# Layer-normalised deformable attention, GELU MLP and a Hartley-domain MLP

A Trainium2 kernel in raw Bass, and a series of changes to it. Each change is traced through the code, then its result is given.

The kernel handles four 16 x 16 images as eight tiles of 128 tokens, two tiles to a batch, with every engine programmed by hand inside one `nc.Block()`. The vector engine, Pool and the scalar engine normalise the tokens. The tensor engine then forms the query image, a strided depthwise convolution for the offsets, the sampled keys and values, and attention with its row maximum subtracted, followed by a GELU MLP and a two-layer MLP on transformed frequencies. Matmuls write eight PSUM banks that are reused under several names, and constants and weights arrive in SBUF by transfers with their own semaphores. Only named semaphores order the engines: each wait must be met by a count that implies that the awaited tile, chunk or transfer is complete.

## The inputs

The reference program's inputs, by name, type and shape:

~~~text
x: float32 [4, 16, 16, 128]
L0_conv_ln_g: float32 [128]
L0_conv_ln_b: float32 [128]
L0_conv_wq: float32 [128, 128]
L0_conv_bq: float32 [128]
L0_conv_wv: float32 [128, 128]
L0_conv_bv: float32 [128]
L0_conv_dw_w: float32 [128, 1, 7, 7]
L0_conv_dw_b: float32 [128]
L0_conv_pw_w: float32 [2, 128, 1, 1]
L0_conv_mq_w: float32 [128, 128]
L0_conv_mq_b: float32 [128]
L0_conv_mk_w: float32 [128, 128]
L0_conv_mk_b: float32 [128]
L0_conv_mv_w: float32 [128, 128]
L0_conv_mv_b: float32 [128]
L0_conv_mo_w: float32 [128, 128]
L0_conv_mo_b: float32 [128]
L0_conv_mlp_w: float32 [128, 128]
L0_conv_mlp_b: float32 [128]
L1_conv_w1: float32 [2, 8, 16, 16]
L1_conv_b1: float32 [2, 8, 16]
L1_conv_w2: float32 [2, 8, 16, 16]
L1_conv_b2: float32 [2, 8, 16]
~~~

## The kernel

This version passes the check below. Parts that the changes do not touch are left out, as marked.

~~~python
from contextlib import ExitStack
import numpy as np
import concourse.bass as bass
from concourse import mybir
ALU = mybir.AluOpType
ACT = mybir.ActivationFunctionType
F32 = mybir.dt.float32
F32R = mybir.dt.float32r
AX_X = mybir.AxisListType.X
B, H, W, C = 4, 16, 16, 128
P = 128
HEADS, HD = 8, 16
KS, PAD, R = 7, 3, 2
HG = H // R
KEYS = HG * HG
TILES = B * 2
EPS = 1e-5
SPARSITY = 0.01
COORD = 4.0 * 0.5 * (W - 1)
def tile_tokens(par):
    return [(2 * h2 + par, 2 * w2 + half) for half in range(2) for h2 in range(8) for w2 in range(8)]
def frequency_pairs(par):
    first, fixed, second, seen = [], [], [], set()
    for h in range(par, H, 2):
        for v in range(W):
            a, b = (h, v), ((-h) % H, (-v) % W)
            if a in seen:
                continue
            seen |= {a, b}
            if a == b:
                fixed.append(a)
            else:
                first.append(a)
                second.append(b)
    return first, fixed, second
PAIRS = [len(frequency_pairs(par)[0]) for par in range(2)]
FIXED = [len(frequency_pairs(par)[1]) for par in range(2)]
SUMS = max(n + f for n, f in zip(PAIRS, FIXED))
CONST_W = {"ident": P, "center": P, "dist": 2 * KEYS, "lower": 1, "vmask": P, "rowsum": 32, "block": 8, "half": 8,
           "wsd": 4 * SUMS, "winv": 2 * P, "cas": P}
CONST = {}
_at = 0
for _name, _w in CONST_W.items():
    CONST[_name] = (_at, _at + _w)
    _at += _w
CONST_N = _at
SOON_N = CONST["wsd"][0]
VECTORS = ["ln_g", "ln_b", "dw_b", "bq", "bv", "mq_b", "mk_b", "mv_b", "b2n", "mo_b", "b1k", "b1n",
           "b2k", "pw0", "pw1"]
VEC = {n: i for i, n in enumerate(VECTORS)}
PH, CG = R * R, P // (R * R)
SHIFTS = [(a, b) for a in (0, -1, 1, -2) for b in (0, -1, 1, -2)]
CHUNK = 4
VEC0 = P + CG + 2 * PH
EARLY_N = VEC0 + len(VECTORS)
TAPS_N = len(SHIFTS) * PH + CG
WEIGHTS = ["wqT", "mq", "wvT", "mk", "mv", "moT", "mlp"]
LATE = {n: (i * P, (i + 1) * P) for i, n in enumerate(WEIGHTS)}
_at = len(WEIGHTS) * P
for _name in ("w1", "w2", "w2T"):
    LATE[_name] = (_at, _at + 32)
    _at += 32
LATE["mo"] = (_at, _at + P)
LATE_N = _at + P
ROWS = ["ln_g", "ln_b", "mlp_b"]
def constants():
    c = {}
    eye = np.eye(P)
    c["ident"] = eye
    def cas(n):
        t = np.arange(n)
        a = 2.0 * np.pi * (np.outer(t, t) % n) / n
        return np.cos(a) + np.sin(a)
    cw = cas(W)
    wsd, winv = np.zeros((P, 2, 2 * SUMS)), np.zeros((P, 2, P))
    for par in range(2):
        first, fixed, second = frequency_pairs(par)
        for row, (h, w) in enumerate(tile_tokens(par)):
            for n, (fh, fv) in enumerate(first + fixed):
                gh, gv = (-fh) % H, (-fv) % W
                s = cw[fv, w] * (fh == h) + cw[gv, w] * (gh == h)
                d = cw[fv, w] * (fh == h) - cw[gv, w] * (gh == h)
                wsd[row, par, n] = 0.5 * s
                if n < len(first):
                    wsd[row, par, len(first) + len(fixed) + n] = 0.5 * d
            for n, (fh, fv) in enumerate(first + fixed + second):
                winv[n, par, row] = cw[fv, w] * (fh == h) / (W * C)
    c["wsd"], c["winv"], c["cas"] = wsd, winv, cas(C)
    c["center"] = eye - 1.0 / C
    p = np.arange(P)[:, None]
    i, j = np.arange(KEYS)[None] // HG, np.arange(KEYS)[None] % HG
    dist = np.zeros((P, 2, KEYS))
    dist[:, 0] = (j + 1.5) * 0.5 * (W - 1) - p % W
    dist[:, 1] = (i + 1.5) * 0.5 * (W - 1) - p // W
    c["dist"] = dist
    c["lower"] = np.full((P, 1), -(H // 2))
    head = np.arange(P) // HD
# ... lines 98 to 103 left out
def picks():
    return np.kron(np.eye(HEADS), np.ones(KEYS)).astype(np.float32)
def reach(shift):
    first = max(0, -shift)
    return first, HG - abs(shift), first + shift
MIX_ORDER = [(0, 0, 0), (0, 0, 1), (1, 0, 0), (4, 1, 0), (4, 1, 1), (1, 0, 1), (0, 1, 0), (0, 1, 1),
             (2, 0, 0), (2, 0, 1), (1, 1, 0), (1, 1, 1), (3, 0, 0), (3, 0, 1), (2, 1, 0), (2, 1, 1),
             (3, 1, 0), (3, 1, 1)]
def build(nc, x_tok, x_chan, early, taps, late, rows, const, pick, out):
    with ExitStack() as ctx:
        def sb(name, shape, dt=F32):
            return ctx.enter_context(nc.sbuf_tensor(name, shape, dt))
        def sem(name):
            return ctx.enter_context(nc.semaphore(name))
# ... lines 118 to 194 left out
        bank = [ctx.enter_context(nc.psum_tensor(f"bank{i}", [P, 512], F32)) for i in range(8)]
# ... lines 196 to 204 left out
        def const_ap(name):
            return cs[:, CONST[name][0]:CONST[name][1]]
        def late_ap(name):
            return lw[:, LATE[name][0]:LATE[name][1]]
        def vec(name):
            i = VEC0 + VEC[name]
            return ew[:, i:i + 1]
# ... lines 212 to 245 left out
        s_ctps, s_ct, s_tps, s_rd, s_pm, s_o1, s_yps, s_yc, s_ys, s_ydps, s_yd, s_fps, s_fin = (
            [sem(f"s_{n}{par}") for par in range(2)]
            for n in ("ctps", "ct", "tps", "rd", "pm", "o1", "yps", "yc", "ys", "ydps", "yd", "fps", "fin"))
        def tap_chunk(engine, c):
            n = CHUNK * PH
            return engine.tensor_tensor(
                diag[:, CHUNK * c:CHUNK * c + CHUNK].rearrange("p m j n -> p (m j) n"),
                tw[:, n * c:n * c + n].unsqueeze(2).broadcast_to([P, n, CG]),
                tw[:, TAPS_N - CG:TAPS_N].unsqueeze(1).broadcast_to([P, n, CG]), ALU.mult)
        def halves(g, par):
            n = 2 * (PAIRS[par] + FIXED[par])
            o = mix_bank[g][par][:, 512 - 2 * n:512].rearrange("p (a b n) -> p a b n", a=2, b=2)
            return o[:, 0], o[:, 1]
        block = ctx.enter_context(nc.Block())
        @block.sync
        def _(sp):
            for b in range(B):
                sp.dma_start(xt[:, 2 * b:2 * b + 2, :], x_tok[:, 2 * b:2 * b + 2, :]).then_inc(d_x[b], 16)
            sp.dma_start(lw[:, 0:LATE_N], late).then_inc(d_late, 16)
            sp.dma_start(cs[:, 0:SOON_N], const[:, 0:SOON_N]).then_inc(d_const, 16)
            sp.dma_start(pk[:], pick).then_inc(d_pick, 16)
            sp.wait_ge(s_qimg, 2 * PH)
            sp.dma_start(cs[:, SOON_N:CONST_N], const[:, SOON_N:CONST_N]).then_inc(d_const2, 16)
            sp.dma_start(xc[:], x_chan).then_inc(d_xc, 16)
            for g in range(2):
# ... lines 271 to 276 left out
        def _(pool):
# ... lines 278 to 281 left out
            for b in range(B):
                pool.wait_ge(s_var, b + 1)
                pool.tensor_tensor(rstd[:, 2 * b:2 * b + 2], vareps[:, 2 * b:2 * b + 2], mhalf[:, 0:2],
                                   ALU.pow).then_inc(s_rstd, 1)
            pool.wait_ge(d_taps, 16)
            pool.wait_ge(s_xn1, 1)
            for c in range(2):
                tap_chunk(pool, c).then_inc(s_diag, 1)
            pool.wait_ge(s_rb, 1)
            pool.wait_ge(s_xn, 4)
            pool.tensor_tensor(xg[:, 0:4, :], xn[:, 0:4, :], rb[:, 0:1, :].broadcast_to([P, 4, C]),
                               ALU.mult).then_inc(s_xg, 1)
            pool.wait_ge(s_xg, 1)
            pool.tensor_tensor(xl[:, 0:4, :], xg[:, 0:4, :], rb[:, 1:2, :].broadcast_to([P, 4, C]),
# ... lines 296 to 299 left out
            pool.tensor_tensor(abpair[:, :, 0], w2pair[:, :, 0], w2pair[:, :, 1], ALU.add).then_inc(s_ab, 1)
            pool.tensor_tensor(abpair[:, :, 1], w2pair[:, :, 0], w2pair[:, :, 1], ALU.subtract).then_inc(s_ab, 1)
            pool.wait_ge(d_const, 16)
            w1pair = lw[:, LATE["w1"][0]:LATE["w1"][1]].rearrange("p (i n) -> p i n", i=2)
            pool.tensor_tensor(bd1[:], w1pair.unsqueeze(2).broadcast_to([C, 2, 8, 16]),
                               block8.unsqueeze(1).unsqueeze(3).broadcast_to([C, 2, 8, 16]), ALU.mult).then_inc(s_bd1, 1)
            pool.wait_ge(s_ab, 2)
            pool.tensor_tensor(abd[:], ab[:].unsqueeze(2).broadcast_to([C, 4, 8, 16]),
                               half8.unsqueeze(1).unsqueeze(3).broadcast_to([C, 4, 8, 16]), ALU.mult).then_inc(s_abd, 1)
            pool.wait_ge(s_abd, 1)
            pool.tensor_tensor(m1[:], ident, abd[:, 1].rearrange("p a n -> p (a n)"), ALU.add).then_inc(s_m1, 1)
            def low(dst, whole, high, done):
                pool.tensor_tensor(dst, whole, high.bitcast(F32), ALU.subtract).then_inc(done, 1)
            pool.wait_ge(s_wt, 2)
            pool.wait_ge(s_qh, 2)
            low(qlo[:, 0:2], qh[:, 0:2], qhr[:, 0:2], s_qlo)
            def keys(b):
                pool.tensor_tensor(kbd[:, b], ksb[:, b:b + 1, :].broadcast_to([C, HEADS, KEYS]),
                                   block8.unsqueeze(2).broadcast_to([C, HEADS, KEYS]), ALU.mult).then_inc(s_kbd, 1)
            def keys_low(b):
                pool.wait_ge(s_kbr, b)
                pool.wait_ge(s_kbd, b)
                low(klo[:, b], kbd[:, b], kbr[:, b], s_klo)
# ... lines 323 to 336 left out
                                   ALU.add).then_inc(s_xc, 1)
            pool.wait_ge(s_iw, 2)
            low(iw[:, 2 * C:3 * C], wmlp, iw[:, C:2 * C], s_iwl)
            for g, t in enumerate(tiles):
                pool.wait_ge(s_xch, g + 1)
                low(xcl[:, t, :], xc[:, t, :], xch[:, t, :], s_xcl)
            for b in range(B):
                pool.wait_ge(s_var2, b + 1)
                pool.tensor_tensor(rstd2[:, 2 * b:2 * b + 2], vareps2[:, 2 * b:2 * b + 2],
                                   mhalf[:, 0:2], ALU.pow).then_inc(s_rstd2, 1)
                if b < 2:
                    pool.wait_ge(s_rows, 1)
                    pool.wait_ge(s_um, 2 * b + 2)
                    pool.tensor_tensor(u[:, 2 * b:2 * b + 2, :], um[:, 2 * b:2 * b + 2, :],
                                       mlp_row[:].unsqueeze(1).broadcast_to([P, 2, C]), ALU.add).then_inc(s_u, 1)
        @block.scalar
        def _(act):
            act.dma_start(ew[:], early).then_inc(d_early, 16)
            act.dma_start(rr[:], rows).then_inc(d_rows, 16)
            act.dma_start(tw[:], taps).then_inc(d_taps, 16)
            act.wait_ge(s_spare, 1)
            act.activation(spare[:, 0:1], spare0[:, 0:1], ACT.Gelu)
            def normalise(b):
                act.wait_ge(s_nmr, b + 1)
                for i in (2 * b, 2 * b + 1)[b == B - 1:]:
                    act.activation(xn[:, i, :], xt[:, i, :], ACT.Identity, bias=nmr[:, i:i + 1],
                                   scale=rstd[:, i:i + 1]).then_inc(s_xn, 1)
            act.wait_ge(d_early, 16)
            for k in range(2):
                act.copy(pwb[:, k, :], vec(f"pw{k}").broadcast_to([C, P])).then_inc(s_pwb, 1)
            normalise(0)
            act.wait_ge(s_rbps, 1)
            act.copy(rb[:], ps_t[1][:, 0:3 * C].rearrange("p (a n) -> p a n", n=C)).then_inc(s_rb, 1)
            normalise(1)
            normalise(2)
            normalise(3)
            act.wait_ge(d_late, 16)
            act.activation(gmlp[:], late_ap("mlp"), ACT.Copy, scale=vec("ln_g")).then_inc(s_gmlp, 1)
            act.wait_ge(d_const, 16)
            act.copy(iw[:, 0:C], ident).then_inc(s_iw, 1)
            act.wait_ge(d_pick, 16)
            act.mul(negpick[:], pk[:], -1.0).then_inc(s_negid, 1)
            act.wait_ge(s_fwps, 1)
            act.copy(fw[:], ps_mix[0][:].rearrange("p (a n) -> p a n", a=4)).then_inc(s_fw, 1)
            act.copy(iw[:, C:2 * C], ps_mix[0][:, 3 * P:4 * P]).then_inc(s_iw, 1)
            act.wait_ge(s_convps, 1)
            act.activation(og[:], ps_t[1][:, 0:256].rearrange("c (b n) -> c b n", b=B), ACT.Gelu,
                           bias=vec("dw_b")).then_inc(s_og, 1)
            act.wait_ge(s_gps, 1)
            act.copy(lw[:, LATE_N:LATE_N + P], ps_s[1][:, 0:P]).then_inc(s_g, 1)
            for n, k in enumerate((1, 0)):
                act.wait_ge(s_off, n + 1)
                act.activation(th[:, k], ps_t[k][:, 0:256].rearrange("p (b n) -> p b n", b=B),
                               ACT.Tanh).then_inc(s_th, 1)
            for i in range(3):
                act.wait_ge(s_dist, min(i, 1) + 1)
                act.activation(absd[:, i], dist[:, min(i, 1)], ACT.Abs,
                               bias=const_ap("lower") if i == 2 else 0.0).then_inc(s_abs, 1)
            def queries(dst, g, done):
                act.wait_ge(s_fb, 1)
                act.wait_ge(s_qhps, g + 1)
                act.activation(dst[:, 2 * g:2 * g + 2], (ps_av, ps_out)[g][:].rearrange("p (b a n) -> p b a n", b=2, a=2),
                               ACT.Identity, bias=fb[:, 0:1]).then_inc(done, 1)
            queries(qhr, 0, s_qh)
            queries(qh, 0, s_qh)
            act.wait_ge(s_itps, 1)
            act.copy(it[:, 1:B], ps_mix[0][:, KEYS:B * KEYS].rearrange("p (b n) -> p b n", b=B - 1)
                     .unsqueeze(2).broadcast_to([C, B - 1, 2, KEYS])).then_inc(s_it, 1)
            act.wait_ge(s_kps, 2)
            act.activation(ksb[:], ps_t[1][:, 0:256].rearrange("p (b n) -> p b n", b=B), ACT.Identity,
                           bias=fb[:, 1:2]).then_inc(s_ksb, 1)
            act.activation(spare[:, 1:2], spare0[:, 0:1], ACT.Exp)
            def keys(b):
                act.wait_ge(s_kbd, b)
                act.copy(kbr[:, b], kbd[:, b]).then_inc(s_kbr, 1)
            def exp(b):
                if b >= 2:
                    act.wait_ge(s_av, b - 1)
                for a in range(2):
                    act.wait_ge(s_st, 2 * b + a + 1)
                    act.activation(pt[:, b % 2, 2 * a:2 * a + 2, :],
                                   ps_t[a][:].rearrange("p (i n) -> p i n", i=2), ACT.Exp).then_inc(s_exp, 1)
            def mlp_scaled(b):
                act.wait_ge(s_rstd2, b + 1)
                for i in range(2):
                    act.activation(um[:, 2 * b + i, :], out_bank[b][:, 256 * i + C:256 * i + 2 * C], ACT.Copy,
                                   scale=rstd2[:, 2 * b + i:2 * b + i + 1]).then_inc(s_um, 1)
            def gelu(b):
                act.wait_ge(*((s_u, b + 1) if b < 2 else (s_u2, 2 * b - 2)))
                t = slice(2 * b, 2 * b + 2)
                act.activation(ug[:, t, :], u[:, t, :], ACT.Gelu).then_inc(s_ug, 1)
            def sums(g, par):
                act.wait_ge(s_ctps[par], g + 1)
                n = 2 * (PAIRS[par] + FIXED[par])
                act.copy(ct[:, g, par, :, 0:n], mix_bank[g][par][:, 0:2 * n].rearrange("p (b n) -> p b n", b=2)
                         ).then_inc(s_ct[par], 1)
            def turned_max(b):
                if b >= 2:
                    act.wait_ge(s_st, 2 * b - 2)
                act.wait_ge(s_mxtps, b + 1)
                act.copy(mxt[:, b % 2], turn_bank[b][0:HEADS, 0:2 * P]).then_inc(s_mxt, 1)
            def differences(g, par):
                act.wait_ge(s_tps[par], g + 1)
                n = PAIRS[par] + FIXED[par]
                act.copy(rd[:, g, par, :, 0:n], halves(g, par)[1]).then_inc(s_rd[par], 1)
            def relus(g, par):
                act.wait_ge(s_pm[par], 2 * g + 2)
                src = pm[:, g, par]
                act.activation(o1k[:, g, par], src, ACT.Relu, bias=vec("b1k")).then_inc(s_o1[par], 1)
                act.activation(o1n[:, g, par], src, ACT.Relu, bias=vec("b1n")).then_inc(s_o1[par], 1)
            def back(g, par):
                act.wait_ge(s_ydps[par], g + 1)
                act.copy(yd[:, g, par], mix_bank[g][par][:, 256:512].rearrange("p (b n) -> p b n", b=2)
                         ).then_inc(s_yd[par], 1)
            def products():
                act.wait_ge(s_flps, 1)
                act.copy(fl[:], ps_mix[0][:].rearrange("p (a n) -> p a n", a=4)).then_inc(s_fl, 1)
            def residual_high(g):
                act.wait_ge(s_xc, g + 1)
                act.copy(xch[:, 4 * g:4 * g + 4, :], xc[:, 4 * g:4 * g + 4, :]).then_inc(s_xch, 1)
# ... lines 457 to 485 left out
            relus(0, 1)
            differences(1, 0)
            differences(1, 1)
            relus(1, 0)
            relus(1, 1)
            back(0, 0)
            back(0, 1)
            back(1, 0)
            back(1, 1)
        @block.vector
        def _(dve):
            def statistics(b):
                dve.wait_ge(d_x[b], 16)
                for i in (2 * b, 2 * b + 1):
                    dve.bn_stats(stats[:, i, :], xt[:, i, :]).then_inc(s_stats, 1)
                for i in (2 * b, 2 * b + 1):
                    dve.wait_ge(s_stats, i + 1)
                    dve.bn_aggr(mv[:, i, :], stats[:, i, :]).then_inc(s_mv, 1)
                dve.wait_ge(s_mv, 2 * b + 2)
                dve.tensor_scalar(vareps[:, 2 * b:2 * b + 2], mv[:, 2 * b:2 * b + 2, 1], EPS, None,
                                  ALU.add).then_inc(s_var, 1)
            def normalise(b):
                i = 2 * b
                dve.wait_ge(s_rstd, b + 1)
                dve.scalar_tensor_tensor(out=nmr[:, i:i + 2], in0=mv[:, i:i + 2, 0], scalar=-1.0,
                                         in1=rstd[:, i:i + 2], op0=ALU.mult, op1=ALU.mult).then_inc(s_nmr, 1)
                if b == B - 1:
                    dve.tensor_scalar(xn[:, i, :], xt[:, i, :], mv[:, i, 0:1], rstd[:, i:i + 1],
                                      ALU.subtract, ALU.mult).then_inc(s_xn1, 1)
            statistics(0)
            statistics(1)
            normalise(0)
            statistics(2)
            normalise(1)
            statistics(3)
            normalise(2)
            dve.wait_ge(d_taps, 16)
            tap_chunk(dve, 2).then_inc(s_diag2, 1)
            normalise(3)
            dve.wait_ge(s_colsum, 1)
            dve.wait_ge(d_early, 16)
            for j in range(PH):
                dve.scalar_tensor_tensor(out=qbias[:, j], in0=ps_t[0][:, 0:CG], scalar=ew[:, P + CG + j:P + CG + j + 1],
                                         in1=ew[:, P:P + CG], op0=ALU.mult, op1=ALU.add).then_inc(s_qbias, 1)
            dve.wait_ge(s_qbias, PH)
            for g in range(2):
                dve.wait_ge(s_qps, g + 1)
                for j in range(PH):
                    i = P + CG + PH + j
                    dve.scalar_tensor_tensor(
                        out=qp[:, j, 2 * g:2 * g + 2].rearrange("p b h w -> p (b h w)").rearrange("p (t n) -> p t n", n=CG),
                        in0=ps_s[g][:, P * j:P * j + P].rearrange("p (t n) -> p t n", n=CG), scalar=ew[:, i:i + 1],
                        in1=qbias[:, j:j + 1, :].broadcast_to([P, PH, CG]),
                        op0=ALU.mult, op1=ALU.add).then_inc(s_qimg, 1)
            tap_chunk(dve, 3).then_inc(s_diag2, 1)
            dve.wait_ge(s_fbps, 1)
            i = VEC0 + VEC["mq_b"]
            dve.tensor_tensor(fb[:, 0:3], ps_mix[1][:, 0:3], ew[:, i:i + 3], ALU.add).then_inc(s_fb, 1)
            dve.wait_ge(s_rb, 1)
            dve.wait_ge(s_xn1, 1)
            dve.wait_ge(s_xn, 7)
            dve.tensor_tensor(xg[:, 4:8, :], xn[:, 4:8, :], rb[:, 0:1, :].broadcast_to([P, 4, C]),
                              ALU.mult).then_inc(s_xg2, 1)
            dve.wait_ge(s_xg2, 1)
            dve.tensor_tensor(xl[:, 4:8, :], xg[:, 4:8, :], rb[:, 1:2, :].broadcast_to([P, 4, C]),
                              ALU.add).then_inc(s_xl2, 1)
            dve.wait_ge(s_gps, 1)
            dve.wait_ge(s_g, 1)
            dve.tensor_tensor(mlp_row[:], ps_s[1][:, P:2 * P], rb[:, 2, :], ALU.add).then_inc(s_rows, 1)
            for i, k in enumerate((1, 0)):
                dve.wait_ge(s_th, i + 1)
                dve.scalar_tensor_tensor(out=dist[:, i], in0=th[:, k], scalar=COORD,
                                         in1=dconst[:, i:i + 1, :].broadcast_to([P, B, KEYS]),
                                         op0=ALU.mult, op1=ALU.add).then_inc(s_dist, 1)
            for i in range(3):
                dve.wait_ge(s_abs, i + 1)
                dve.tensor_scalar(hat[:, i], absd[:, i], -1.0, 0.0, ALU.add, ALU.min).then_inc(s_hat, 1)
                if i >= 1:
                    dve.wait_ge(s_hat, i + 1)
                    dve.tensor_tensor(wt[:, i - 1], hat[:, 0], hat[:, i], ALU.mult).then_inc(s_wt, 1)
            dve.wait_ge(s_fb3ps, 1)
            dve.tensor_tensor(ob[:], ps_mix[1][:, 0:1], vec("mo_b"), ALU.add).then_inc(s_ob, 1)
            dve.tensor_tensor(fb[:, 3:4], ps_mix[1][:, 1:2], vec("b2n"), ALU.add).then_inc(s_fb3, 1)
            dve.wait_ge(s_it0ps, 1)
            dve.tensor_copy(it[:, 0], ps_s[0][:, 0:KEYS].unsqueeze(1).broadcast_to([C, 2, KEYS])).then_inc(s_it0, 1)
            def row_max(b):
                if b >= 2:
                    dve.wait_ge(s_mxtps, b - 1)
                for q in range(2):
                    dve.wait_ge(s_s, 2 * b + q + 1)
                    dve.tensor_reduce(mx[:, b % 2, q], ps_s[q][:].rearrange("p (i n) -> p i n", n=KEYS),
                                      AX_X, ALU.max).then_inc(s_mx, 1)
            def divide(b):
                dve.wait_ge(s_av, b + 1)
                if b >= 2:
                    dve.wait_ge(s_at, b - 1)
                    dve.wait_ge(s_out, b - 1)
                dve.reciprocal(rs[:, b % 2], av_bank[b % 2][:, 256:512]).then_inc(s_rs, 1)
                dve.wait_ge(s_rs, b + 1)
                dve.tensor_tensor(at[:, b % 2].rearrange("c a n -> c (a n)"), av_bank[b % 2][:, 0:256],
                                  rs[:, b % 2], ALU.mult).then_inc(s_at, 1)
            def keys(dst, b, done):
                dve.scalar_tensor_tensor(out=dst[:, b], in0=ps_av[:, KEYS * b:KEYS * b + KEYS].unsqueeze(1)
                                         .broadcast_to([C, HEADS, KEYS]), scalar=fb[:, 1:2],
                                         in1=block8.unsqueeze(2).broadcast_to([C, HEADS, KEYS]), op0=ALU.add,
                                         op1=ALU.mult).then_inc(done, 1)
            dve.wait_ge(s_kps, 1)
            keys(kbr, 0, s_kbr0)
# ... lines 594 to 596 left out
            dve.tensor_tensor(vbd[:], ps_mix[1][:].rearrange("p (b n) -> p b n", b=B),
                              const_ap("vmask").unsqueeze(1).broadcast_to([P, B, C]), ALU.mult).then_inc(s_vbd, 1)
            def z(b, i=None):
                a = out_bank[b][:].rearrange("p (i n) -> p i n", i=2)[:, :, 0:C]
                return a if i is None else a[:, i, :]
            def moments(b):
                t = slice(2 * b, 2 * b + 2)
                dve.wait_ge(s_out, b + 1)
                for i in range(2):
                    dve.bn_stats(stats2[:, 2 * b + i, :], z(b, i)).then_inc(s_stats2, 1)
                for i in (2 * b, 2 * b + 1):
                    dve.wait_ge(s_stats2, i + 1)
                    dve.bn_aggr(mv2[:, i, :], stats2[:, i, :]).then_inc(s_mv2, 1)
                dve.wait_ge(s_mv2, 2 * b + 2)
                dve.tensor_scalar(vareps2[:, t], mv2[:, t, 1], EPS, None, ALU.add).then_inc(s_var2, 1)
            def mlp_in(b):
                dve.wait_ge(s_rstd2, b + 1)
                for i in range(2):
                    dve.scalar_tensor_tensor(out=u[:, 2 * b + i, :], in0=out_bank[b][:, 256 * i + C:256 * i + 2 * C],
                                             scalar=rstd2[:, 2 * b + i:2 * b + i + 1], in1=mlp_row[:],
                                             op0=ALU.mult, op1=ALU.add).then_inc(s_u2, 1)
            def block_out(b):
                t = slice(2 * b, 2 * b + 2)
                dve.wait_ge(s_ug, b + 1)
                dve.tensor_tensor(x1[:, t, :], ug[:, t, :], z(b), ALU.add).then_inc(s_x1, 1)
            def plus_minus(g, par):
                na, nf = PAIRS[par], FIXED[par]
                t, r = halves(g, par)[0], rd[:, g, par, :, 0:na + nf]
                dve.wait_ge(s_rd[par], g + 1)
                dve.tensor_tensor(pm[:, g, par, :, 0:na + nf], t, r, ALU.add).then_inc(s_pm[par], 1)
                dve.tensor_tensor(pm[:, g, par, :, na + nf:P], t[:, :, 0:na], r[:, :, 0:na],
                                  ALU.subtract).then_inc(s_pm[par], 1)
            def threshold(g, par):
                y = mix_bank[g][par][:, 0:256].rearrange("p (b n) -> p b n", b=2)
                dve.wait_ge(s_yps[par], g + 1)
                dve.tensor_scalar(yc[:, g, par], y, lim[:, 0:1], lim[:, 1:2], ALU.max, ALU.min
                                  ).then_inc(s_yc[par], 1)
                dve.wait_ge(s_yc[par], g + 1)
                dve.tensor_tensor(ys[:, g, par], y, yc[:, g, par], ALU.subtract).then_inc(s_ys[par], 1)
            def finish(g, par):
                dve.wait_ge(s_fps[par], g + 1)
                t = slice(4 * g + par, 4 * g + par + 3, 2)
                dve.tensor_tensor(fin[:, t, :], mix_bank[g][par][:, 0:256].rearrange("p (b n) -> p b n", b=2),
                                  x1[:, t, :], ALU.add).then_inc(s_fin[par], 1)
            dve.wait_ge(s_fb3, 1)
            dve.tensor_scalar(lim[:, 0:1], fb[:, 3:4], -1.0, -SPARSITY, ALU.mult, ALU.add).then_inc(s_lim, 1)
            dve.tensor_scalar(lim[:, 1:2], fb[:, 3:4], -1.0, SPARSITY, ALU.mult, ALU.add).then_inc(s_lim, 1)
            dve.wait_ge(s_lim, 2)
            dve.wait_ge(s_rows, 1)
# ... lines 646 to 671 left out
            finish(0, 1)
            finish(1, 0)
            finish(1, 1)
        @block.tensor
        def _(pe):
            def mm(o, lhsT, rhs, start=True, stop=True):
                return pe.matmul(o, lhsT, rhs, start=start, stop=stop, skip_group_check=True)
            def warm(bank_, n):
                for _ in range(n):
                    mm(bank_[:, 0:P], ones[:], ones[:])
            pe.wait_ge(s_ones, 1)
            warm(ps_out, 6)
            pe.wait_ge(d_early, 16)
            def part(o, k, lhsT, rhs, start=True):
                return pe.matmul(o, lhsT, rhs, start=start, stop=True, skip_group_check=True,
                                 tile_position=(0, CG * k))
            for k in range(PH):
                q = slice(CG * k, CG * k + CG)
                last = part(ps_t[0][q, 0:CG], k, ones[:, 0:CG], wq[:, q])
            last.then_inc(s_colsum, 1)
            pe.wait_ge(d_rows, 16)
            mm(ps_t[1][:, 0:3 * C], ones[0:1, :], rr[:]).then_inc(s_rbps, 1)
            for g in range(2):
                for i in range(4):
                    if i % 2 == 0:
                        warm(ps_out, 1 if g + i else 2)
                    t = 4 * g + i
                    pe.wait_ge(*((s_xn1, 1) if t == 6 else (s_xn, min(t + 1, 7))))
                    for j in range(PH):
                        n = P * j + CG * i
                        for k in range(PH):
                            q = slice(CG * k, CG * k + CG)
                            last = part(ps_s[g][q, n:n + CG], k, xn[:, 4 * g + i, CG * j:CG * j + CG], wq[:, q],
                                        start=(i == 0 and j == 0))
                last.then_inc(s_qps, 1)
            pe.wait_ge(d_late, 16)
            mm(ps_mix[0][:, 0:P], late_ap("wqT"), late_ap("mq"))
            mm(ps_mix[0][:, P:2 * P], late_ap("wvT"), late_ap("mk"), start=False)
            mm(ps_mix[0][:, 2 * P:3 * P], late_ap("wvT"), late_ap("mv"), start=False)
            pe.wait_ge(s_gmlp, 1)
            pe.wait_ge(d_const, 16)
            mm(ps_mix[0][:, 3 * P:4 * P], const_ap("center"), gmlp[:], start=False).then_inc(s_fwps, 1)
            mm(ps_mix[1][:, 0:1], late_ap("mq"), vec("bq"))
            mm(ps_mix[1][:, 1:2], late_ap("mk"), vec("bv"), start=False)
            mm(ps_mix[1][:, 2:3], late_ap("mv"), vec("bv"), start=False).then_inc(s_fbps, 1)
            pe.wait_ge(s_rb, 1)
            pe.wait_ge(s_qimg, 2 * PH)
            cps = ps_t[1][:, 0:256].rearrange("c (b h w) -> c b h w", b=B, h=HG)
            for n, (sh, sw) in enumerate(SHIFTS):
                if n % CHUNK == 0:
                    c = n // CHUNK
                    pe.wait_ge(*((s_diag, c + 1) if c < 2 else (s_diag2, c - 1)))
                (oh, nh, ih), (ow, nw, iw_) = reach(sh), reach(sw)
                for j in range(PH):
# ... lines 726 to 731 left out
            def queries(g):
                pe.wait_ge((s_xl, s_xl2)[g], 1)
                for i in range(4):
                    o = (ps_av, ps_out)[g][:, 256 * (i // 2):256 * (i // 2) + 256]
                    last = mm(o.rearrange("p (a m) -> p a m", a=2)[:, :, 64 * (i % 2):64 * (i % 2) + 64], wqq,
                              xl[:, 4 * g + i, :].rearrange("p (h a w) -> p a h w", a=2, w=8), start=(i == 0))
                last.then_inc(s_qhps, 1)
# ... lines 739 to 749 left out
            for i in range(2):
                pe.wait_ge(s_wt, i + 1)
                for b in range(B):
                    for c in range(2):
                        last = pe.matmul((ps_mix[0] if b else ps_s[0])[KEYS * c:KEYS * c + KEYS, KEYS * b:KEYS * b + KEYS],
                                         wt[:, i, b, :], xt[:, 2 * b + i, c:C:2], start=(b < 2 and i == 0),
                                         stop=(i == 1), skip_group_check=True, tile_position=(0, KEYS * c))
# ... lines 757 to 760 left out
            pe.wait_ge(s_qh, 2)
            mm(ps_av[:, 0:KEYS], wvk, it[:, 0, 0, :]).then_inc(s_kps, 1)
            pe.wait_ge(s_it, 1)
            mm(ps_t[1][:, 0:256], wvk, it[:, :, 0, :]).then_inc(s_kps, 1)
            def values_in():
                pe.wait_ge(s_ob, 1)
                pe.wait_ge(s_fb3, 1)
                for b in range(B):
                    last = mm(ps_mix[1][:, P * b:P * b + P], it[:, b].rearrange("c i n -> c (i n)"), wvv,
                              start=(b == 0))
                last.then_inc(s_vps, 1)
            def scores_q(b):
                pe.wait_ge(*((s_kbr, b) if b else (s_kbr0, 1)))
                if b == 0:
                    pe.wait_ge(s_g, 1)
                    pe.wait_ge(s_rows, 1)
                if b == 2:
                    pe.wait_ge(s_qh2, 1)
                if b >= 1:
                    pe.wait_ge(s_mx, 2 * b)
                for q in range(2):
                    mm(ps_s[q][:], qhr[:, b, q, :], kbr[:, b].rearrange("c i n -> c (i n)")).then_inc(s_s, 1)
            def scores_k(b, a):
                def product(i, k, q, start=False):
                    h = 4 * a + 2 * i
                    mm(ps_t[a][:, 256 * i:256 * i + 256], k[:, b, h:h + 2].rearrange("c i n -> c (i n)"),
                       q[:, b].rearrange("c a n -> c (a n)"), start=start, stop=False)
# ... lines 788 to 802 left out
            def turn_max(b):
                pe.wait_ge(s_mx, 2 * b + 2)
                if b == 0:
                    pe.wait_ge(s_kbd0, 1)
                elif b == 1:
                    pe.wait_ge(s_vbd, 1)
                else:
                    pe.wait_ge(s_mxt, b)
                for q in range(2):
                    last = pe.transpose(turn_bank[b][0:HEADS, P * q:P * q + P], mx[:, b % 2, q], ident)
                last.then_inc(s_mxtps, 1)
            def shift(b):
                if b == 0:
                    pe.wait_ge(s_negid, 1)
                pe.wait_ge(s_mxt, b + 1)
                for a in range(2):
                    for i in range(2):
                        n = P * (2 * a + i)
                        last = mm(ps_t[a][:, 256 * i:256 * i + 256], negpick[:, n:n + P], mxt[:, b % 2], start=False)
                    last.then_inc(s_st, 1)
# ... lines 823 to 838 left out
            def residual(b):
# ... lines 840 to 843 left out
                elif b == 1:
                    pe.wait_ge(s_mxt, 4)
                else:
                    pe.wait_ge(s_mx, 8)
                for par in range(2):
# ... lines 849 to 852 left out
            def project(b):
                pe.wait_ge(s_at, b + 1)
                for par in range(2):
                    last = mm(out_bank[b][:, 256 * par:256 * par + 256], at[:, b % 2, par], mo_g, start=False)
                last.then_inc(s_out, 1)
            def sums(g, par):
                if g == 0:
                    pe.wait_ge(s_exp, 8)
                else:
                    pe.wait_ge(s_at, 3 + par)
                for b in range(2):
                    pe.wait_ge(s_x1, 2 * g + b + 1)
                    n = 2 * (PAIRS[par] + FIXED[par])
                    last = mm(mix_bank[g][par][:, n * b:n * b + n], x1[:, 4 * g + 2 * b + par, :], wsd[:, par, 0:n],
                              start=(b == 0))
                last.then_inc(s_ctps[par], 1)
            def layer1(g, par):
                pe.wait_ge(s_ct[par], g + 1)
                n = PAIRS[par] + FIXED[par]
                t, r = halves(g, par)
                mm(t, w0, ct[:, g, par, :, 0:n])
                mm(r, w1, ct[:, g, par, :, n:2 * n], start=False).then_inc(s_tps[par], 1)
            def layer2(g, par):
                na, nf = PAIRS[par], FIXED[par]
                o = mix_bank[g][par][:, 0:256].rearrange("p (b n) -> p b n", b=2)
                pe.wait_ge(s_o1[par], 2 * g + 2)
                mm(o, wk, o1k[:, g, par], start=True, stop=False)
                src = o1n[:, g, par]
                if nf:
                    mm(o[:, :, na:na + nf], wn, src[:, :, na:na + nf], start=False)
                mm(o[:, :, 0:na], wn, src[:, :, na + nf:P], start=False)
                mm(o[:, :, na + nf:P], wn, src[:, :, 0:na], start=False).then_inc(s_yps[par], 1)
            def back_c(g, par):
                pe.wait_ge(s_ys[par], g + 1)
                for b in range(2):
                    last = mm(mix_bank[g][par][:, 256 + P * b:256 + P * b + P], ys[:, g, par, b, :], cas,
                              start=(b == 0))
                last.then_inc(s_ydps[par], 1)
            def back_w(g, par):
                pe.wait_ge(s_yd[par], g + 1)
                mm(mix_bank[g][par][:, 0:256], winv[:, par, :], yd[:, g, par].rearrange("p b n -> p (b n)")
                   ).then_inc(s_fps[par], 1)
            def products():
                pe.wait_ge(d_const2, 16)
                pe.wait_ge(s_bd1, 1)
                pe.wait_ge(s_m1, 1)
                for i in range(2):
                    mm(ps_mix[0][:, P * i:P * i + P], cas, bd1[:, i].rearrange("p a n -> p (a n)"), start=(i == 0))
                at_, bt_ = (abd[:, i].rearrange("p a n -> p (a n)") for i in (2, 3))
                mm(ps_mix[0][:, 2 * P:3 * P], at_, m1[:], start=False)
                mm(ps_mix[0][:, 3 * P:4 * P], bt_, m1[:], start=False, stop=False)
                mm(ps_mix[0][:, 3 * P:4 * P], at_, ident, start=False).then_inc(s_flps, 1)
            scores_q(0)
            values_in()
            scores_k(0, 0)
            products()
            turn_max(0)
            scores_k(0, 1)
            for b in range(3):
                shift(b)
                if b == 0:
                    scores_q(1)
                if b >= 1:
                    values(b - 1)
                if b == 2:
                    residual(0)
                    project(0)
                scores_k(b + 1, 0)
# ... lines 921 to 953 left out
def lay_out(x, i):
# ... lines 955 to 967 left out
    spread = lambda v: np.tile(v.reshape(PH, CG).T, (PH, 1))
# ... lines 969 to 988 left out
def kernel(**inputs):
    import concourse.bacc as bacc
    from concourse.bass_utils import run_bass_kernel_spmd as run
    inputs = {n: np.asarray(v) for n, v in inputs.items()}
    arrays = lay_out(inputs["x"], inputs)
    nc = bacc.Bacc("TRN2", target_bir_lowering=False, num_devices=1)
    args = [nc.dram_tensor(f"in_{n}", a.shape, F32, kind="ExternalInput").ap() for n, a in arrays.items()]
    out = nc.dram_tensor("out_tiles", (P, TILES, C), F32, kind="ExternalOutput").ap()
    build(nc, *args, out)
    r = run(nc, [{f"in_{n}": a for n, a in arrays.items()}], core_ids=[0])
    o = np.asarray(r.results[0]["out_tiles"]).reshape(2, 8, 8, B, 2, C)
    return np.ascontiguousarray(o.transpose(3, 1, 4, 2, 0, 5).reshape(B, H, W, C))
~~~

## The check

Each version is built for the chip and then run in the instruction-level simulator with its race detector on. The run must end, and the outputs must be finite and agree with the reference within bounds. A version can fail by a data race (a PSUM bank conflict among them), a semaphore race, a deadlock, NaN or inf, wrong values, a read of memory that it has not written, or a refusal by the build. The simulator fills memory that was never written with NaN and refuses most reads of bytes that still belong to an earlier tile.

## Change 1, to the kernel above

~~~diff
--- before.py
+++ after.py
@@ -519,8 +519,6 @@
             normalise(1)
             statistics(3)
             normalise(2)
-            dve.wait_ge(d_taps, 16)
-            tap_chunk(dve, 2).then_inc(s_diag2, 1)
             normalise(3)
             dve.wait_ge(s_colsum, 1)
             dve.wait_ge(d_early, 16)
@@ -528,6 +526,7 @@
                 dve.scalar_tensor_tensor(out=qbias[:, j], in0=ps_t[0][:, 0:CG], scalar=ew[:, P + CG + j:P + CG + j + 1],
                                          in1=ew[:, P:P + CG], op0=ALU.mult, op1=ALU.add).then_inc(s_qbias, 1)
             dve.wait_ge(s_qbias, PH)
+            dve.wait_ge(d_taps, 16)
             for g in range(2):
                 dve.wait_ge(s_qps, g + 1)
                 for j in range(PH):
@@ -537,7 +536,7 @@
                         in0=ps_s[g][:, P * j:P * j + P].rearrange("p (t n) -> p t n", n=CG), scalar=ew[:, i:i + 1],
                         in1=qbias[:, j:j + 1, :].broadcast_to([P, PH, CG]),
                         op0=ALU.mult, op1=ALU.add).then_inc(s_qimg, 1)
-            tap_chunk(dve, 3).then_inc(s_diag2, 1)
+                tap_chunk(dve, 2 + g).then_inc(s_diag2, 1)
             dve.wait_ge(s_fbps, 1)
             i = VEC0 + VEC["mq_b"]
             dve.tensor_tensor(fb[:, 0:3], ps_mix[1][:, 0:3], ew[:, i:i + 3], ALU.add).then_inc(s_fb, 1)
@@ -694,7 +693,7 @@
             for g in range(2):
                 for i in range(4):
                     if i % 2 == 0:
-                        warm(ps_out, 1 if g + i else 2)
+                        warm(ps_out, 2)
                     t = 4 * g + i
                     pe.wait_ge(*((s_xn1, 1) if t == 6 else (s_xn, min(t + 1, 7))))
                     for j in range(PH):
~~~

The vector engine's `tap_chunk` calls for chunks 2 and 3 move to follow one group each of the `qp` image work, and every `warm(ps_out, ...)` in that tensor loop issues two matmuls. Two things are to be checked: whether the convolution's waits on `s_diag2` still cover the `diag` chunks it reads, and whether the extra warm-up writes leave nothing in `ps_out` that a later reader sees.

The convolution takes `c = n // CHUNK` and for chunks 2 and 3 waits `(s_diag2, c - 1)`, counts 1 and 2. The vector engine raises `s_diag2` in `tap_chunk(dve, 2 + g)`: g = 0 writes `diag[:, 8:12]` and makes the count 1, g = 1 writes `diag[:, 12:16]` and makes it 2. `dve.wait_ge(d_taps, 16)` stands ahead of the loop, so `tw` has landed. The loop's own waits, `s_qps` at 1 and 2, come from query matmuls that use no `diag`, so no circle forms and each count covers its chunk.

Each `warm` writes `ps_out[:, 0:P]` on the tensor engine's queue, ahead of `queries`. Group 1 there writes 4 x 128 = 512 distinct columns of `ps_out`, the first matmul with `start=(i == 0)`. The Trainium skill's page "PSUM — Partial Sum Buffer" states that such a matmul clears the written bits of the whole bank, so the others overwrite. The scalar engine reads the bank after `s_qhps` reaches 2, when no warm-up value is left.

Verdict: it passes the check.

Result: the version passed the check.

## Change 2, on top of change 1

~~~diff
--- before.py
+++ after.py
@@ -36,8 +36,8 @@
 PAIRS = [len(frequency_pairs(par)[0]) for par in range(2)]
 FIXED = [len(frequency_pairs(par)[1]) for par in range(2)]
 SUMS = max(n + f for n, f in zip(PAIRS, FIXED))
-CONST_W = {"ident": P, "center": P, "dist": 2 * KEYS, "lower": 1, "vmask": P, "rowsum": 32, "block": 8, "half": 8,
-           "wsd": 4 * SUMS, "winv": 2 * P, "cas": P}
+CONST_W = {"ident": P, "wsd": 4 * SUMS, "winv": 2 * P, "cas": P, "center": P, "dist": 2 * KEYS, "lower": 1,
+           "vmask": P, "rowsum": 32, "block": 8, "half": 8}
 CONST = {}
 _at = 0
 for _name, _w in CONST_W.items():
~~~

The change reorders `CONST_W` so that `wsd`, `winv` and `cas` follow `ident`, which moves every later column offset and the split point `SOON_N`. Two things are to be checked: whether the host's `const` array is packed in the order `CONST` gives, and whether each reader of `center`, `dist`, `vmask` and `block` waits for the transfer that brings its columns.

`const_ap` slices `cs` by `CONST`, so the on-chip offsets move with the dictionary. The host's packing decides which values a column receives and has no bearing on when it arrives, so the second place decides.

With KEYS = 64 and SUMS = 66, `ident` is columns 0:128, `wsd` 128:392, `winv` 392:648, `cas` 648:776 and `center` 776:904. `SOON_N` is `CONST["wsd"][0]`, now 128, so the transfer that raises `d_const` brings `ident` alone. `center`, `dist`, `vmask` and `block` come with `d_const2`, issued only after `sp.wait_ge(s_qimg, 2 * PH)`.

The tensor engine waits for `s_gmlp` and for `d_const` at 16, then runs `mm(ps_mix[0][:, 3 * P:4 * P], const_ap("center"), gmlp[:], start=False)`. Its wait on `d_const2` stands in `products`, further down its queue. The eighth `s_qimg` takes four vector operations after `s_qps` reaches 2, and a whole transfer follows; the tensor engine goes from that same `s_qps` through three matmuls and its waits on `d_late`, `s_gmlp` and `d_const`, none of them behind `d_const2`, to this one. It reads columns of `cs` that nothing has filled.

Verdict: it reads memory that it has not written, or goes out of bounds.

Result: the version read memory that it had not written, or went out of bounds.

~~~text
RuntimeError: Attempt to read data for sbuf tensor cs (id: 14) accessed memory that's uninitialized
~~~

## Change 3, to the kernel above

~~~diff
--- before.py
+++ after.py
@@ -537,13 +537,15 @@
                         in0=ps_s[g][:, P * j:P * j + P].rearrange("p (t n) -> p t n", n=CG), scalar=ew[:, i:i + 1],
                         in1=qbias[:, j:j + 1, :].broadcast_to([P, PH, CG]),
                         op0=ALU.mult, op1=ALU.add).then_inc(s_qimg, 1)
-            tap_chunk(dve, 3).then_inc(s_diag2, 1)
+            dve.wait_ge(d_taps, 16)
+            for c in range(2, 4):
+                tap_chunk(dve, c).then_inc(s_diag2, 1)
             dve.wait_ge(s_fbps, 1)
             i = VEC0 + VEC["mq_b"]
             dve.tensor_tensor(fb[:, 0:3], ps_mix[1][:, 0:3], ew[:, i:i + 3], ALU.add).then_inc(s_fb, 1)
             dve.wait_ge(s_rb, 1)
-            dve.wait_ge(s_xn1, 1)
-            dve.wait_ge(s_xn, 7)
+            dve.wait_ge(s_xn1, 4)
+            dve.wait_ge(s_xn, 4)
             dve.tensor_tensor(xg[:, 4:8, :], xn[:, 4:8, :], rb[:, 0:1, :].broadcast_to([P, 4, C]),
                               ALU.mult).then_inc(s_xg2, 1)
             dve.wait_ge(s_xg2, 1)
~~~

The vector engine now issues `tap_chunk` for chunks 2 and 3 after the `qp` work, and its waits before the second `xg` product become four on `s_xn1` and four on `s_xn`. Two things are to be checked: whether `s_xn1` and `s_xn` reach counts that cover `xn[:, 4:8]`, and whether `s_diag2` still signals chunks 2 and 3 in the order the convolution expects.

The scalar `normalise` raises `s_xn` 2 + 2 + 2 + 1 = 7 times, for tiles 0 to 5 and 7. `s_xn1` is raised once, by the vector engine at `b == B - 1`, for tile 6. `dve.wait_ge(s_xn1, 4)` therefore never passes, and `s_xn` at 4 would cover only tiles 0 to 3. That stall shows only when every engine has stopped, and the convolution needs nothing behind it.

After `normalise(2)` the vector engine still runs `tap_chunk(dve, 2).then_inc(s_diag2, 1)`, making the count 1. After the eight `qp` operations the new loop writes chunk 2 again, count 2, then chunk 3, count 3. The tensor engine waits for `s_qimg` at 8, which covers `qp`, and for `s_diag2` at 1, which the early write meets. The second write of `diag[:, 8:12]` is unordered against its reads of chunk 2: a data race. That rewrite repeats the same values, but count 2, awaited for chunk 3, arrives before chunk 3 is written, so a chip could also read chunk 3 too early.

Verdict: it fails with a data race.

Result: the version failed with a data race.

~~~text
RaceCondition: Single-core race (core 0)
READ(diag) without proper synchronization with prior op WRITE(diag) which is DVE instruction #39, but this READ is only synchronized with DVE instructions through #38.
Prior Instruction I-365 : DVE TensorTensor wait:S[d_taps]>=16 out=[dt.float32@diag_set+1024:[[2048, 128], [1, 512]]] in=[dt.float32@tw_set+32:[[96, 128], [1, 16], [0, 32]], dt.float32@tw_set+64:[[96, 128], [0, 16], [1, 32]]] op=AluOpType.mult  update:S[s_diag2]++1
Current Instruction I-735 :  PE Matmult wait:S[s_diag2]>=1 out=[dt.float32@bank3_set:[[512, 32], [64, 4], [1, 56]]] in=[dt.float32@qp_set+8:[[1024, 128], [64, 4], [1, 56]], dt.float32@diag_set+1024:[[2048, 128], [1, 32]]] start_tensor_calc=False stop_tensor_calc=True tile_size=(128, 32) tile_position=(0, 0) 
~~~

## Change 4, on top of change 1

~~~diff
--- before.py
+++ after.py
@@ -358,9 +358,8 @@
             act.activation(spare[:, 0:1], spare0[:, 0:1], ACT.Gelu)
             def normalise(b):
                 act.wait_ge(s_nmr, b + 1)
-                for i in (2 * b, 2 * b + 1)[b == B - 1:]:
-                    act.activation(xn[:, i, :], xt[:, i, :], ACT.Identity, bias=nmr[:, i:i + 1],
-                                   scale=rstd[:, i:i + 1]).then_inc(s_xn, 1)
+                act.activation(xn[:, 2 * b + 1, :], xt[:, 2 * b + 1, :], ACT.Identity, bias=nmr[:, b:b + 1],
+                               scale=rstd[:, 2 * b + 1:2 * b + 2]).then_inc(s_xn1, 1)
             act.wait_ge(d_early, 16)
             for k in range(2):
                 act.copy(pwb[:, k, :], vec(f"pw{k}").broadcast_to([C, P])).then_inc(s_pwb, 1)
~~~

The scalar engine's `normalise` now writes only the odd tile of each batch, takes its bias from `nmr[:, b:b + 1]` and increments `s_xn1` instead of `s_xn`. Two things are to be checked: whether column `b` of `nmr` holds the shift for tile `2 * b + 1`, and whether every tile of `xn` still has a writer whose semaphore reaches the counts awaited.

The vector engine writes `nmr[:, i:i + 2]` with `i = 2 * b`, so column k holds the shift of tile k. Tile `2 * b + 1` now takes column `b`: tile 1 takes tile 0's shift, tile 3 takes tile 1's. These wrong values show only in the outputs.

The scalar engine writes tiles 1, 3, 5 and 7 and the vector engine tile 6. Tiles 0, 2 and 4 have lost their writer and `s_xn` its increments, so the tensor engine halts at `s_xn` 1, which shows only once all engines stand still. Before that, `s_xn1` breaks. The version it starts from raises it once, for tile 6; now the scalar engine raises it four times as well. `pool.wait_ge(s_xn1, 1)` can be met by tile 1 or by tile 6. The vector engine reaches tile 6 through `s_rstd` at 4, which Pool raises ahead of that wait, and through no scalar `normalise`. Its increment is ordered neither against the scalar engine's first nor after Pool's wait: a semaphore race.

Verdict: it fails with a semaphore race.

Result: the version failed with a semaphore race.

~~~text
SemaphoreRace: DVE (I-341) increments semaphore 122:s_xn1 from 3 to 4 and is not ordered after Pool (I-87)'s wait for it >= 1, which can be met by Activation (I-156) (incremented it to 1) and also by this update: on hardware the wait may pass after either.
~~~

## Change 5, to the kernel above

~~~diff
--- before.py
+++ after.py
@@ -365,9 +365,9 @@
             for k in range(2):
                 act.copy(pwb[:, k, :], vec(f"pw{k}").broadcast_to([C, P])).then_inc(s_pwb, 1)
             normalise(0)
+            normalise(1)
             act.wait_ge(s_rbps, 1)
             act.copy(rb[:], ps_t[1][:, 0:3 * C].rearrange("p (a n) -> p a n", n=C)).then_inc(s_rb, 1)
-            normalise(1)
             normalise(2)
             normalise(3)
             act.wait_ge(d_late, 16)
@@ -507,11 +507,10 @@
             def normalise(b):
                 i = 2 * b
                 dve.wait_ge(s_rstd, b + 1)
-                dve.scalar_tensor_tensor(out=nmr[:, i:i + 2], in0=mv[:, i:i + 2, 0], scalar=-1.0,
-                                         in1=rstd[:, i:i + 2], op0=ALU.mult, op1=ALU.mult).then_inc(s_nmr, 1)
-                if b == B - 1:
-                    dve.tensor_scalar(xn[:, i, :], xt[:, i, :], mv[:, i, 0:1], rstd[:, i:i + 1],
-                                      ALU.subtract, ALU.mult).then_inc(s_xn1, 1)
+                dve.tensor_scalar(nmr[:, b:b + 1], mv[:, i + 1, 0:1], rstd[:, i + 1:i + 2], -1.0,
+                                  ALU.mult, ALU.mult).then_inc(s_nmr, 1)
+                dve.tensor_scalar(xn[:, i, :], xt[:, i, :], mv[:, i, 0:1], rstd[:, i:i + 1],
+                                  ALU.subtract, ALU.mult).then_inc(s_xn, 1)
             statistics(0)
             statistics(1)
             normalise(0)
~~~

The vector engine's `normalise` now writes one `nmr` column per batch and every even `xn` tile, incrementing `s_xn`, and the scalar engine's `normalise(1)` precedes its `rb` copy. Two things are to be checked: whether each `nmr` column that the scalar engine reads holds its tile's shift, and whether `s_xn1` still reaches the count that its waiters need.

The vector engine's `normalise(b)` puts the shift of tile `2 * b + 1` into `nmr[:, b:b + 1]`, while the scalar loop still passes `bias=nmr[:, i:i + 1]`. Tile 0 gets column 0, which is tile 1's shift. Tile 1 gets column 1, written at b = 1 and not covered by `s_nmr` at 1. The removed branch `if b == B - 1` held the increment of `s_xn1`, so the waits for 1 in Pool, vector and tensor queues are never met. That stall shows only when all engines have stopped.

An earlier fault is a doubled writer. The vector engine raises `s_nmr` with the `nmr` column, and only its next instruction writes `xn[:, i, :]` for i = 0 and raises `s_xn`. The scalar loop `for i in (2 * b, 2 * b + 1)[b == B - 1:]` still writes tile 0 as well, behind `act.wait_ge(s_nmr, b + 1)` alone. Count 1 covers the column and not the tile write after it. Both engines write `xn[:, 0, :]` unordered, a data race at the scalar engine's first `xn` write, before tile 1's bias is read.

Verdict: it fails with a data race.

Result: the version failed with a data race.

~~~text
RaceCondition: Single-core race (core 0)
WRITE(xn) without proper synchronization with prior op WRITE(xn) which is DVE instruction #12, but this WRITE is only synchronized with DVE instructions through #11.
Prior Instruction I-320 : DVE TensorScalarPtr out=[dt.float32@xn_set:[[1024, 128], [1, 128]]] in=[dt.float32@xt_set:[[1024, 128], [1, 128]], dt.float32@mv_set:[[16, 128], [1, 1]], dt.float32@rstd_set:[[8, 128], [1, 1]]] op0=AluOpType.subtract reverse0=False op1=AluOpType.mult reverse1=False apply_transpose=False is_tensor_scalar_addr=False is_scalar_tensor_tensor=False is_tensor_tensor_scan=False negate_second_output=False  update:S[s_xn]++1
[cut]
~~~
